# Two cross-attention layers, a ternary feed-forward and a routed expert layer

A Trainium2 kernel in raw Bass, and a series of changes to it. Each change is traced through the code, then its result is given.

The kernel runs each engine's own instruction stream through the same phases: a first cross-attention (`attn0`), a feed-forward (`ffn0`), a second cross-attention (`attn1`), routing, and an expert layer over sorted 128-row blocks. `staged` unrolls the first and last sequences and loops over pairs in between; within one iteration an engine works on several sequences at once, named `nxt`, `far`, `fur`, `prv` and `old`. In `attn0`, PE writes projections and scores to PSUM banks, VectorE adds biases and reduces, ScalarE copies, exponentiates and spreads K into `k_diag`, and GpSimd makes the low parts of Q and K, shifts scores and scales probabilities. Hand-overs are counted semaphores: a producer raises one by a fixed amount per sequence, head group or block, and a consumer waits for the count that its index implies, both before reading and before reusing a buffer. In the expert phase SP loads blocks into four slots of `rows_n` and `rows_x`, and GpSimd scatters the results back to the output.

## The inputs

The reference program's inputs, by name, type and shape:

~~~text
x: float32 [32, 128, 128]
ctx_1024: float32 [32, 120, 128]
fside_Bx16xSxS2_0: float32 [32, 16, 128, 120]
mask_Bx1xSxS2_ik1: int32 [32, 1, 128, 120]
g_xattn: float32 [2]
g_ffn: float32 [2]
L0_xattn_Wq: float32 [128, 128]
L0_xattn_bq: float32 [128]
L0_xattn_Wk: float32 [128, 128]
L0_xattn_bk: float32 [128]
L0_xattn_Wv: float32 [128, 128]
L0_xattn_bv: float32 [128]
L0_xattn_Wo: float32 [128, 128]
L0_xattn_bo: float32 [128]
L0_ffn_w_up: float32 [512, 128]
L0_ffn_w_down: float32 [128, 512]
L1_xattn_Wq: float32 [128, 1024]
L1_xattn_Wk: float32 [128, 1024]
L1_xattn_Wv: float32 [128, 1024]
L1_xattn_Wo: float32 [1024, 128]
L1_ffn_w_gate: float32 [128, 8]
L1_ffn_b_gate: float32 [8]
L1_ffn_W1: float32 [8, 128, 512]
L1_ffn_b1: float32 [8, 512]
L1_ffn_W2: float32 [8, 512, 128]
L1_ffn_b2: float32 [8, 128]
~~~

## The kernel

This version passes the check below. Parts that the changes do not touch are left out, as marked.

~~~python
from contextlib import ExitStack
import concourse.bass as bass
from concourse import mybir
F32 = mybir.dt.float32
F32R = mybir.dt.float32r
BF16 = mybir.dt.bfloat16
I32 = mybir.dt.int32
ALU = mybir.AluOpType
ACT = mybir.ActivationFunctionType
AX_X = mybir.AxisListType.X
H = 16
HB = 4
NB = H // HB
LN_EPS = 1e-5
RMS_EPS = 1e-8
MASKED = -1.0e30
def at_least(eng, sem, value):
    if not isinstance(value, int) or value > 0:
        eng.wait_ge(sem, value)
def live(k, n):
    return not isinstance(k, int) or 0 <= k < n
def staged(eng, n, body, ahead=1):
    end = (n - ahead) // 2
    for it in range(max(-ahead, -2), 4):
        body(it, it // 2, it % 2)
    with eng.Fori(2, end) as pair:
        body(pair * 2, pair, 0)
        body(pair * 2 + 1, pair, 1)
    for it in range(end * 2, n + 2):
        body(it, it // 2, it % 2)
def staged_slots(eng, n, body):
    for it in range(-1, 4):
        body(it, it // 4, it % 4)
    turns = (n - 1) // 4
    with eng.Fori(1, turns) as turn:
        for k in range(4):
            body(turn * 4 + k, turn, k)
    for it in range(4 * turns, n + 2):
        body(it, it // 4, it % 4)
def build(nc, x, ctx_in, bias, mask, g_xattn, g_ffn, Wq0, bq0, Wk0, bk0, Wv0, bv0, Wo0, bo0, w_up, w_down,
          Wq1, Wk1, Wv1, Wo1, w_gate, b_gate, W1, b1, W2, b2, out):
    B, L, D = x.shape
    S = ctx_in.shape[1]
    HD0 = Wq0.shape[1] // H
    HD1 = Wq1.shape[1] // H
    F = w_up.shape[0]
    FC = F // 128
# ... lines 48 to 51 left out
    E, _, M = W1.shape
    MC = M // 128
# ... lines 54 to 56 left out
    NT = B * L
    BLOCKS = NT // 128 + E - 1
    GATE, TOKEN, REC = 2 * D, 2 * D + 1, 2 * D + 2
    stack = ExitStack()
    with stack:
        def sb(name, shape, dt=F32):
            return stack.enter_context(nc.sbuf_tensor(name, shape, dt))
        def sem(name):
            return stack.enter_context(nc.semaphore(name))
        bank = [stack.enter_context(nc.psum_tensor(f"bank{i}", [128, 512], F32)) for i in range(8)]
# ... lines 67 to 180 left out
        sorted_rows = nc.dram_tensor("sorted_rows", [BLOCKS * 128, REC], F32, kind="Internal").ap()
# ... lines 182 to 224 left out
        def bcast(row, n):
            return row.rearrange("(o d) -> o d", o=1).to_broadcast([n, row.shape[0]])
        block = stack.enter_context(nc.Block())
        @block.sync
        def _(sp):
            def load_x(it, par):
                at_least(sp, a["ln"], it - 1)
                sp.dma_start(xs[:, bass.ds(it, 1), :].rearrange("l o d -> l (o d)"),
                             x[bass.ds(it, 1), :, :].rearrange("o l d -> (o l) d")).then_inc(x0_in[par], 16)
            def load_ctx0(it, par):
                at_least(sp, a["xcT_pe"], it - 1)
                sp.dma_start(ctx_tok[:, par, :], ctx_in[bass.ds(it, 1), :, :].rearrange("o s d -> (o s) d")
                             ).then_inc(ctx0_in[par], 16)
            def load_seq(it, par):
                if live(it + 1, B) and not (isinstance(it, int) and it == 0):
                    load_ctx0(it + 1, 1 - par)
                at_least(sp, a["mask"], it - 1)
                sp.dma_start(mask_i[:, par, :], mask[bass.ds(it, 1), 0, :, :].rearrange("o l s -> (o l) s")).then_inc(mask_in[par], 16)
                for j in range(NB):
                    at_least(sp, a["biased"], NB * (it - 2) + j + 1)
# ... lines 245 to 268 left out
            sp.dma_start(sorted_rows.rearrange("(j p) c -> p j c", p=128),
                         blank[:].unsqueeze(1).to_broadcast([128, BLOCKS, REC])).then_inc(blanked, 16)
            with sp.Fori(1, B // 2 - 1) as pair:
                load_seq(pair * 2, 0)
# ... lines 273 to 283 left out
            def load_ctx(it, par):
                at_least(sp, c["xcT_pe"], it - 1)
                sp.dma_start(ctx_tok[:, par, :], ctx_in[bass.ds(it, 1), :, :].rearrange("o s d -> (o s) d")).then_inc(ctx1_in[par], 16)
            sp.wait_ge(a["xcT_pe"], B)
            load_ctx(0, 0)
            load_ctx(1, 1)
            with sp.Fori(1, B // 2) as pair:
                load_ctx(pair * 2, 0)
                load_ctx(pair * 2 + 1, 1)
            sp.wait_ge(c["p_pe"], NB * B)
            sp.dma_start(b1_t[:], bcast(b1.rearrange("e m -> (e m)"), 128)).then_inc(late_in, 16)
            sorted_blocks = sorted_rows.rearrange("(j p) c -> j p c", p=128)
            def load_rows(it, use, slot):
                if live(it, BLOCKS):
                    at_least(sp, ex["xT_pe"], it - 3)
                    sp.wait_ge(ro["placed"], 16 * B)
                    sp.dma_start(rows_n[:, slot, :], sorted_blocks[bass.ds(it, 1), :, 0:D].rearrange("o p c -> (o p) c")
                                 ).then_inc(rows_in[slot], 16)
                late, late_slot = it - 2, (slot + 2) % 4
                if live(late, BLOCKS):
                    at_least(sp, rows_out[late_slot], (use + (slot - 2) // 4) * 16)
                    sp.wait_ge(ro["placed"], 16 * B)
                    sp.dma_start(rows_x[:, late_slot, :], sorted_blocks[bass.ds(late, 1), :, D:REC].rearrange("o p c -> (o p) c")
                                 ).then_inc(x_in[late_slot], 16)
            for it in range(8):
                load_rows(it, it // 4, it % 4)
            with sp.Fori(2, BLOCKS // 4) as turn:
                for k in range(4):
                    load_rows(turn * 4 + k, turn, k)
            for it in range(BLOCKS // 4 * 4, BLOCKS + 2):
                load_rows(it, it // 4, it % 4)
        W_ALL = 16 * 6
        @block.gpsimd
        def _(pool):
            with nc.allow_non_contiguous_dma(reason="two 512-byte vectors laid along partitions"):
                for t in range(3):
                    pool.dma_start(bq0_col[R1 * t:R1 * t + R1, :], bq0.rearrange("(j r) -> r j", r=R1)).then_inc(g_in, 16)
                    pool.dma_start(bk0_col[R1 * t:R1 * t + R1, :], bk0.rearrange("(j r) -> r j", r=R1)).then_inc(g_in, 16)
            pool.dma_start(gates[:, 0:2], bcast(g_xattn, 128)).then_inc(g_in, 16)
            pool.dma_start(gates[:, 2:4], bcast(g_ffn, 128)).then_inc(g_in, 16)
            pool.memset(ones[:], 1.0).then_inc(consts_set, 1)
            pool.memset(ident[:], 1.0).then_inc(consts_set, 1)
# ... lines 326 to 335 left out
            pool.memset(blank[:, 0:TOKEN], 0.0).then_inc(ro["tables"], 1)
            pool.memset(blank[:, TOKEN:REC].bitcast(I32), 1 << 30).then_inc(ro["tables"], 1)
            pool.memset(before[:], 1.0).then_inc(ro["tables"], 1)
            pool.memset(before_e[:], 1.0).then_inc(ro["tables"], 1)
# ... lines 340 to 345 left out
            pool.iota(experts[:], pattern=[[0, B], [1, E]], base=0, channel_multiplier=0,
                      allow_small_or_imprecise_dtypes=True).then_inc(ro["tables"], 1)
            pool.iota(block_rows[:], pattern=[[128, B]], base=0, channel_multiplier=0,
                      allow_small_or_imprecise_dtypes=True).then_inc(ro["tables"], 1)
            pool.iota(block_no[:], pattern=[[1, BLOCKS]], base=0, channel_multiplier=0,
                      allow_small_or_imprecise_dtypes=True).then_inc(ro["tables"], 1)
            pool.iota(rec[:, :, TOKEN:REC].bitcast(I32), pattern=[[128, B]], base=0, channel_multiplier=1
                      ).then_inc(ro["tables"], 1)
            def inv_std(it, par, s):
                pool.wait_ge(s["stats"], 2 * it + 2)
                at_least(pool, s["ln"], it - 1)
                pool.tensor_tensor(rstd[:, par:par + 1], mv[:, par, 1:2], powers[:, 3:4], ALU.add).then_inc(s["rstd"], 1)
                pool.wait_ge(s["rstd"], 2 * it + 1)
                pool.tensor_tensor(rstd[:, par:par + 1], rstd[:, par:par + 1], powers[:, 1:2], ALU.pow
                                   ).then_inc(s["rstd"], 1)
            def attn0(it, half, par):
                nxt, fur = it + 1, it + 3
                def alone_after_last():
                    if live(it - 1, B):
                        pool.wait_ge(a["normed"], NB * it)
                    else:
                        pool.wait_ge(a["rstd"], 2 * it + 6)
                def shift(j):
                    s = sc[:, par, HB * j:HB * j + HB, :]
                    pool.wait_ge(a["max"], NB * it + j + 1)
                    pool.tensor_tensor(s, s, mx[:, par, HB * j:HB * j + HB].unsqueeze(2).to_broadcast([L, HB, S]),
                                       ALU.subtract).then_inc(a["shifted"], 1)
                if live(nxt, B):
                    k_low = k_st[R1:2 * R1]
                    pool.wait_ge(a["k_hi"], nxt + 1)
                    alone_after_last()
                    pool.tensor_tensor(k_low, k_f32[R1:2 * R1], k_low.bitcast(F32), ALU.subtract).then_inc(a["k_lo"], 1)
                    pool.wait_ge(a["k_lo"], nxt + 1)
                if live(it, B):
                    shift(1)
                    shift(2)
                if live(nxt, B):
                    q_low = q_st[2 * R1:R3, 1 - par]
                    pool.wait_ge(a["q_hi"], nxt + 1)
                    pool.wait_ge(a["k_lo"], nxt + 1)
                    if live(it, B):
                        pool.wait_ge(a["shifted"], 2 * it + 2)
                    pool.tensor_tensor(q_low, q_f32[2 * R1:R3], q_low.bitcast(F32), ALU.subtract).then_inc(a["q_lo"], 1)
                    pool.wait_ge(a["q_lo"], nxt + 1)
                if live(fur, B):
                    inv_std(fur, 1 - par, a)
                if live(it, B):
                    for j in range(NB):
                        scale_probs(it, par, j, a)
            def scale_probs(it, par, j, s):
                p = sc[:, par, HB * j:HB * j + HB, :]
                pool.wait_ge(s["rden"], NB * it + j + 1)
                pool.tensor_tensor(p, p, rden[:, par, HB * j:HB * j + HB].unsqueeze(2).to_broadcast([L, HB, S]),
                                   ALU.mult).then_inc(s["normed"], 1)
            inv_std(0, 0, a)
            staged(pool, B, attn0, ahead=3)
            def powers_of_var(s, with_root):
                pool.wait_ge(s["var"], 7)
                pool.tensor_tensor(tmp_all[:, 4, :], tmp_all[:, 3, :], powers[:, 1:2].to_broadcast([128, B]), ALU.pow
                                   ).then_inc(s["pow"], 1)
                if with_root:
                    pool.tensor_tensor(tmp_all[:, 5, :], tmp_all[:, 2, :], powers[:, 0:1].to_broadcast([128, B]), ALU.pow
                                       ).then_inc(s["pow"], 1)
            powers_of_var(f, True)
            def ffn_rms(it, half, par):
                if live(it - 1, B):
                    pool.wait_ge(f["sq"], it)
                    at_least(pool, f["eps"], it - 2)
                    pool.tensor_tensor(rms[:, 1 - par:2 - par], ssq[:, 1 - par:2 - par], powers[:, 0:1], ALU.pow
                                       ).then_inc(f["rms"], 1)
            staged(pool, B, ffn_rms)
            powers_of_var(c, False)
            def attn1(it, half, par):
                if live(it, B):
                    for j in range(NB):
                        scale_probs(it, par, j, c)
# ... lines 422 to 426 left out
            for b in range(B):
                pool.indirect_dma_start(out=sorted_rows, out_offset=bass.IndirectOffsetOnAxis(ap=place[:, b:b + 1], axis=0),
                                        in_=rec[:, b, :], in_offset=None, bounds_check=BLOCKS * 128 - 1, oob_is_err=False
                                        ).then_inc(ro["placed"], 16)
            out_rows = out.rearrange("b l d -> (b l) d")
            def store_rows(it, use, slot):
                old = it - 2
                oslot = (slot + 2) % 4
                if live(old, BLOCKS):
                    pool.wait_ge(ex["y"], old + 1)
                    at_least(pool, ex["idle"], old)
                    pool.tensor_tensor(idle[:], powers[:, 0:1], powers[:, 0:1], ALU.add).then_inc(ex["idle"], 1)
                    pool.indirect_dma_start(out=out_rows,
                                            out_offset=bass.IndirectOffsetOnAxis(
                                                ap=rows_x[:, oslot, TOKEN - D:REC - D].bitcast(I32), axis=0),
                                            in_=y_out[:, oslot, :], in_offset=None, bounds_check=NT - 1, oob_is_err=False
                                            ).then_inc(rows_out[oslot], 16)
            staged_slots(pool, BLOCKS, store_rows)
            for n in range(4):
                pool.wait_ge(rows_out[n], 16 * ((BLOCKS - n + 3) // 4))
        @block.tensor
        def _(pe):
            pe.wait_ge(consts_set, 6)
            def attn0(it, half, par):
# ... lines 451 to 454 left out
                def transpose_probs(j):
                    if live(prv, B):
                        pe.wait_ge(a["normed"], NB * prv + j + 1)
                        at_least(pe, a["prT"], NB * prv + j - 1)
                        for n in range(HB):
                            mm = pe.transpose(bank[4 + j % 2][0:S, n * L:n * L + L], sc[:, npar, HB * j + n, :], ident[:])
                        mm.then_inc(a["t_pe"], 1)
                def scores(j):
                    if live(it, B):
                        b_ = bank[j % 2][:, 0:HB * S].rearrange("p (h s) -> p h s", h=HB)
                        at_least(pe, a["biased"], NB * it + j - 1)
                        if j == 0:
                            pe.wait_ge(a["mask"], it + 1)
                            pe.wait_ge(a["q_lo"], it + 1)
                            pe.wait_ge(a["k_diag"], HB * it + HB)
                        pe.matmul(b_, ident_bf[:], mask_b[:, par, :].unsqueeze(1).to_broadcast([L, HB, S]),
                                  start=True, stop=False)
                        pe.matmul(b_, q_st[:, par, j, :], k_diag[:, par, HB * j:HB * j + HB, :], start=False, stop=True
                                  ).then_inc(a["s_pe"], 1)
                scores(0)
                transpose_probs(0)
                if live(nxt, B):
                    at_least(pe, a["v"], nxt)
                    for j in range(NB):
                        mm = pe.matmul(bank[3][0:R3, j * L:j * L + L], wq0_st[:, j, :, :].rearrange("p t r -> p (t r)"), xT,
                                       start=(j == 0), stop=(j == NB - 1), skip_group_check=True)
                    mm.then_inc(a["q_pe"], 1)
                scores(1)
                transpose_probs(1)
                scores(2)
                transpose_probs(2)
                scores(3)
                transpose_probs(3)
                if live(far, B):
                    pe.wait_ge(a["ln"], far + 1)
                    pe.wait_ge(ctx0_in[par], half * 16 + 32)
                    at_least(pe, a["k_f32"], far)
                    pe.transpose(bank[2][:, 0:L], xn[:, par, :], ident[:])
                    pe.transpose(bank[2][:, L:L + S], ctx_tok[:, par, :], ident[0:S, 0:S]).then_inc(a["xcT_pe"], 1)
                if live(nxt, B):
                    pe.wait_ge(a["q_f32"], nxt + 1)
                    pe.matmul(bank[3][0:S, 0:H * HD0], cT, wv0[:], start=True, stop=False)
                    pe.matmul(bank[3][0:S, 0:H * HD0], ones[0:1, 0:S], bv0_row[:], start=False, stop=True
                              ).then_inc(a["v_pe"], 1)
                if live(old, B):
                    pe.wait_ge(a["oT"], old + 1)
                    at_least(pe, a["x"], old)
                    pe.matmul(bank[7][:, 0:D], o0T[:], wo0[:], start=True, stop=False)
                    pe.matmul(bank[7][:, 0:D], ones[0:1, 0:L], bo0_row[:], start=False, stop=True).then_inc(a["y_pe"], 1)
                if live(far, B):
                    pe.wait_ge(a["xcT"], far + 1)
                    for j in range(NB):
                        mm = pe.matmul(bank[2][0:R3, j * S:j * S + S], wk0_st[:, j, :, :].rearrange("p t r -> p (t r)"),
                                       xcT[:, par, L:L + S], start=(j == 0), stop=(j == NB - 1), skip_group_check=True)
                    mm.then_inc(a["k_pe"], 1)
                if live(prv, B):
                    pe.wait_ge(a["prT"], NB * prv + NB)
                    pe.wait_ge(a["v"], prv + 1)
                    at_least(pe, a["oT"], prv)
                    for h in range(H):
                        mm = pe.matmul(bank[6][:, 0:L], v0[:, npar, h, :], prT[:, h, :], start=(h == 0), stop=(h == H - 1))
                    mm.then_inc(a["pv_pe"], 1)
            pe.wait_ge(wvo0_in, 64)
            pe.wait_ge(weights_set, 1)
            staged(pe, B, attn0, ahead=3)
            pe.wait_ge(a["x"], B)
            pe.wait_ge(w_in, W_ALL)
# ... lines 522 to 555 left out
            def ffn0(it, half, par):
                nxt, prv, old = it + 1, it - 1, it - 2
                npar = 1 - par
                if live(it, B):
                    pe.wait_ge(f["xT"], it + 1)
                    at_least(pe, f["gel"], it - 1)
                    pe.matmul(bank[par][:, 0:F].rearrange("l (c f) -> l c f", c=FC), xcT[:, par, 0:L], upT, start=True, stop=True).then_inc(f["up_pe"], 1)
                if live(nxt, B):
                    pe.wait_ge(f["ln"], nxt + 1)
                    at_least(pe, f["xT"], nxt - 1)
                    pe.transpose(bank[4 + npar][:, 0:L], xn[:, npar, :], ident[:]).then_inc(f["xT_pe"], 1)
                if live(old, B):
                    pe.wait_ge(f["gelT"], old + 1)
# ... lines 569 to 584 left out
                def transpose_probs(j):
                    pe.wait_ge(c["normed"], NB * prv + j + 1)
                    at_least(pe, c["prT"], NB * prv + j - 1)
                    for n in range(HB):
                        mm = pe.transpose(bank[2 + j % 2][0:S, n * L:n * L + L], sc[:, npar, HB * j + n, :], ident[:])
                    mm.then_inc(c["p_pe"], 1)
                def scores(j):
                    pe.wait_ge(c["u"], NB * it + j + 1)
                    at_least(pe, c["shifted"], NB * it + j - 1)
                    hi, lo = xcT_hi[:, par, 0:L], xcT_lo[:, par, 0:L]
                    uh = u_hi[:, par, HB * j:HB * j + HB, :].rearrange("p h s -> p (h s)")
                    ul = u_lo[:, par, HB * j:HB * j + HB, :].rearrange("p h s -> p (h s)")
                    b_ = bank[j % 2][:, 0:HB * S]
                    pe.matmul(b_, hi, uh, start=True, stop=False)
                    pe.matmul(b_, hi, ul, start=False, stop=False)
                    pe.matmul(b_, lo, uh, start=False, stop=True).then_inc(c["s_pe"], 1)
                def project_u(j):
                    at_least(pe, c["u"], NB * nxt + j)
                    for n in range(HB):
                        mm = pe.matmul(bank[4][:, n * S:n * S + S], kq1[:, HB * j + n, :], xcT[:, npar, L:L + S],
                                       start=(n == 0), stop=(n == HB - 1), skip_group_check=True)
                    mm.then_inc(c["u_pe"], 1)
                def project_w(j):
                    at_least(pe, c["w"], NB * it + j)
                    hi, lo = xcT_hi[:, par, L:L + S], xcT_lo[:, par, L:L + S]
                    vh = vo1_hi[:, HB * j:HB * j + HB, :].rearrange("p h n -> p (h n)")
                    vl = vo1_lo[:, HB * j:HB * j + HB, :].rearrange("p h n -> p (h n)")
                    b_ = bank[5][0:S, :]
                    pe.matmul(b_, hi, vh, start=True, stop=False)
                    pe.matmul(b_, hi, vl, start=False, stop=False)
                    pe.matmul(b_, lo, vh, start=False, stop=True).then_inc(c["w_pe"], 1)
# ... lines 616 to 665 left out
            pe.matmul(bank[5][:, 0:B * E].rearrange("p (e b) -> p b e", e=E), ones_bf[0:B, :], seq_before[:], start=False, stop=True)
            pe.matmul(bank[6][:, 0:E], ones_bf[0:B, :], seq_count[:], start=True, stop=True).then_inc(ro["pe"], 1)
            def expert(it, use, slot):
                nxt, prv, old = it + 1, it - 1, it - 2
                par = slot % 2
                npar = 1 - par
                nslot = (slot + 1) % 4
                if live(it, BLOCKS):
                    e = pe.value_load(block_e[0:1, bass.ds(it, 1)], min_val=0, max_val=E - 1)
                    pe.wait_ge(ex["xT"], it + 1)
                    at_least(pe, ex["hid"], it - 1)
                    pe.matmul(bank[par][:, 0:M], rowT[:, par, :], w1_t[:, bass.ds(e * M, M)], start=True, stop=True
                              ).then_inc(ex["up_pe"], 1)
                if live(nxt, BLOCKS):
                    pe.wait_ge(rows_in[nslot], (use + (slot + 1) // 4) * 16 + 16)
                    at_least(pe, ex["xT"], nxt - 1)
                    pe.transpose(bank[4 + npar][:, 0:128], rows_n[:, nslot, :], ident[:]).then_inc(ex["xT_pe"], 1)
                if live(old, BLOCKS):
                    e = pe.value_load(block_e[0:1, bass.ds(old, 1)], min_val=0, max_val=E - 1)
                    pe.wait_ge(ex["hidT"], old + 1)
                    at_least(pe, ex["y2"], old - 1)
                    for n in range(MC):
                        mm = pe.matmul(bank[6 + par][:, 0:D], hidT[:, par, n, :], w2_t[:, bass.ds(e * (MC * D) + n * D, D)],
                                       start=(n == 0), stop=(n == MC - 1))
                    mm.then_inc(ex["y_pe"], 1)
                if live(prv, BLOCKS):
                    pe.wait_ge(ex["hid"], prv + 1)
                    at_least(pe, ex["hidT"], prv - 1)
                    for n in range(MC):
                        mm = pe.transpose(bank[2 + npar][:, n * 128:n * 128 + 128], hid[:, npar, n * 128:n * 128 + 128],
                                          ident[:])
                    mm.then_inc(ex["t_pe"], 1)
            pe.wait_ge(ro["blocks"], 1)
            staged_slots(pe, BLOCKS, expert)
        @block.scalar
        def _(act):
            act.wait_ge(g_in, 16 * 8)
            act.activation(tg[:], gates[:], ACT.Tanh).then_inc(tanh_set, 1)
            def attn0(it, half, par):
                nxt, far, prv = it + 1, it + 2, it - 1
                npar = 1 - par
                def copy_probs(j):
                    act.wait_ge(a["t_pe"], NB * prv + j + 1)
                    at_least(act, a["pv_pe"], prv)
                    act.copy(prT[:, HB * j:HB * j + HB, :].rearrange("p h l -> p (h l)"), bank[4 + j % 2][0:S, :]
                             ).then_inc(a["prT"], 1)
                def exponent(j):
                    if j in (1, 2):
                        p = sc[:, par, HB * j:HB * j + HB, :]
                        act.wait_ge(a["shifted"], 2 * it + j)
                        act.activation(p, p, ACT.Exp).then_inc(a["exp"], 1)
                    else:
                        act.wait_ge(a["neg_max"], 2 * it + 1 + j // 3)
                        for h in range(HB * j, HB * j + HB):
                            p = sc[:, par, h, :]
                            e = act.activation(p, p, ACT.Exp, bias=neg_max[:, par, h:h + 1])
                        e.then_inc(a["exp"], 1)
                def spread_k(n):
                    act.wait_ge(a["k_lo"], nxt + 1)
                    at_least(act, a["s_pe"], NB * (nxt - 1))
                    act.mul(k_diag[:, npar].rearrange("p (j n) s -> p n j s", n=HB)[:, n], k_st.bitcast(F32),
                            own_head[0:R3, n:n + 1]).then_inc(a["k_diag"], 1)
                if live(prv, B):
                    copy_probs(0)
                if live(it, B):
                    exponent(0)
                if live(prv, B):
                    copy_probs(1)
                if live(nxt, B):
                    act.wait_ge(a["q_f32"], nxt + 1)
                    at_least(act, a["s_pe"], NB * (nxt - 1))
                    act.copy(q_st[:, npar], q_f32).then_inc(a["q_hi"], 1)
                if live(prv, B):
                    copy_probs(2)
                    copy_probs(3)
                if live(far, B):
                    act.wait_ge(a["xcT_pe"], far + 1)
                    at_least(act, a["v_pe"], far - 1)
                    act.copy(xcT[:, par, :], bank[2][:, 0:L + S]).then_inc(a["xcT"], 1)
                if live(it, B):
                    exponent(1)
                if live(nxt, B):
                    spread_k(0)
                if live(it, B):
                    exponent(2)
                if live(nxt, B):
                    spread_k(1)
                    spread_k(2)
                if live(it, B):
                    exponent(3)
                if live(nxt, B):
                    spread_k(3)
                if live(far, B):
                    act.wait_ge(a["k_f32"], far + 1)
                    at_least(act, a["k_diag"], HB * far)
                    act.copy(k_st, k_f32).then_inc(a["k_hi"], 1)
                if live(prv, B):
                    act.wait_ge(a["pv_pe"], prv + 1)
                    at_least(act, a["y_pe"], prv)
                    act.copy(o0T[:], bank[6][:, 0:L]).then_inc(a["oT"], 1)
                if live(nxt, B):
                    act.wait_ge(a["v_pe"], nxt + 1)
                    at_least(act, a["pv_pe"], nxt - 1)
                    act.copy(v0_diag[npar], bank[3][0:S, 0:H * HD0].rearrange("s (h d) -> s h d", h=H)
                             ).then_inc(a["v"], 1)
            act.wait_ge(consts_set, 6)
            act.wait_ge(padded, 2)
            staged(act, B, attn0, ahead=3)
            act.wait_ge(prep_pe, 1)
            for w, b_ in ((wq1T, 1), (wk1T, 3), (wv1T, 5)):
                for n in range(2):
                    act.copy(w[:, 4 * n:4 * n + 4, :].rearrange("p c d -> p (c d)"), bank[b_ + n][:]).then_inc(prep_a, 1)
            act.wait_ge(prep_pe, 3)
            act.copy(upT, bank[1][:].rearrange("p (c d) -> p c d", c=FC)).then_inc(prep_a, 1)
            act.mul(downT, bank[2][:].rearrange("p (c d) -> p c d", c=FC), tg[:, 2:3]).then_inc(prep_a, 1)
            act.wait_ge(prep_pe, 4)
# ... lines 782 to 790 left out
            def ffn0(it, half, par):
                nxt, prv = it + 1, it - 1
                npar = 1 - par
                if live(nxt, B):
                    act.wait_ge(f["xT_pe"], nxt + 1)
                    at_least(act, f["up_pe"], nxt - 1)
                    act.copy(xcT[:, npar, 0:L], bank[4 + npar][:, 0:L]).then_inc(f["xT"], 1)
                if live(it, B):
                    act.wait_ge(f["up_pe"], it + 1)
# ... lines 800 to 802 left out
                if live(prv, B):
                    act.wait_ge(f["t_pe"], prv + 1)
                    at_least(act, f["y_pe"], prv - 1)
                    act.copy(gelT[:, npar, :, :].rearrange("p c l -> p (c l)"), bank[2 + npar][:]).then_inc(f["gelT"], 1)
            staged(act, B, ffn0)
            def attn1(it, half, par):
                nxt, far, prv = it + 1, it + 2, it - 1
                npar = 1 - par
                def copy_probs(j):
                    act.wait_ge(c["p_pe"], NB * prv + j + 1)
                    at_least(act, c["y_pe"], prv)
                    act.copy(prT[:, HB * j:HB * j + HB, :].rearrange("p h l -> p (h l)"), bank[2 + j % 2][0:S, :]
                             ).then_inc(c["prT"], 1)
                def exponent(j):
                    p = sc[:, par, HB * j:HB * j + HB, :]
                    act.wait_ge(c["shifted"], NB * it + j + 1)
                    act.activation(p, p, ACT.Exp).then_inc(c["exp"], 1)
                def high_u(j):
                    act.wait_ge(c["u_pe"], NB * nxt + j + 1)
                    at_least(act, c["s_pe"], NB * (nxt - 2) + j + 1)
                    act.copy(u_hi[:, npar, HB * j:HB * j + HB, :].rearrange("p h s -> p (h s)"),
                             bank[4][:, 0:HB * S]).then_inc(c["u_hi"], 1)
# ... lines 825 to 840 left out
            def route(it, half, par):
                nxt = it + 1
                npar = 1 - par
                if live(nxt, B):
                    act.wait_ge(ro["xT_pe"], nxt + 1)
                    at_least(act, ro["l_pe"], nxt - 1)
                    act.copy(xcT[:, npar, 0:L], bank[npar][:, 0:L]).then_inc(ro["xT"], 1)
# ... lines 848 to 865 left out
        def _(dve):
# ... lines 867 to 871 left out
            dve.wait_ge(g_in, 16 * 8)
            dve.tensor_scalar(bq0_col[0:R3, :], bq0_col[0:R3, :], SCALE0, None, ALU.mult).then_inc(chained, 1)
            dve.wait_ge(consts_set, 5)
            dve.reduce_sum(own_part[0:R3], ident[0:R3, 0:R3].rearrange("p (t n d) -> p t n d", t=3, n=HB), AX_X
                           ).then_inc(padded, 1)
            dve.wait_ge(padded, 1)
            dve.reduce_sum(own_head[0:R3], own_part[0:R3].rearrange("p t n -> p n t"), AX_X).then_inc(padded, 1)
            dve.wait_ge(tanh_set, 1)
            dve.wait_ge(wvo0_in, 64)
# ... lines 881 to 884 left out
            def all_scales(s, rows_done, with_rms):
                me, mo, ve, vo = (stats_all[:, :, n] for n in (1, 4, 2, 5))
                t = [tmp_all[:, n, :] for n in range(6)]
                dve.wait_ge(rows_done, B)
                dve.tensor_tensor(t[0], me, mo, ALU.add).then_inc(s["var"], 1)
                dve.tensor_tensor(t[1], me, mo, ALU.subtract).then_inc(s["var"], 1)
                dve.tensor_tensor(t[2], ve, vo, ALU.add).then_inc(s["var"], 1)
                dve.wait_ge(s["var"], 3)
                dve.tensor_scalar(mean_all[:], t[0], 0.5, None, ALU.mult).then_inc(s["var"], 1)
# ... lines 894 to 898 left out
                dve.wait_ge(s["var"], 6)
                dve.tensor_scalar(t[3], t[2], LN_EPS, None, ALU.add).then_inc(s["var"], 1)
                if not with_rms:
                    dve.wait_ge(s["pow"], 1)
                    dve.tensor_copy(scale_all[:], t[4]).then_inc(s["scale"], 1)
                else:
                    dve.wait_ge(s["pow"], 2)
                    dve.tensor_tensor(t[0], t[5], t[4], ALU.mult).then_inc(s["scale"], 1)
                    dve.wait_ge(s["scale"], 1)
                    dve.tensor_scalar(t[1], t[0], RMS_EPS, None, ALU.add).then_inc(s["scale"], 1)
                    dve.wait_ge(s["scale"], 2)
                    dve.reciprocal(t[0], t[1]).then_inc(s["scale"], 1)
                    dve.wait_ge(s["scale"], 3)
                    dve.tensor_tensor(scale_all[:], t[0], t[4], ALU.mult).then_inc(s["scale"], 1)
            def seq_rows(k):
                return xs[:, bass.ds(k, 1), :].rearrange("l o d -> l (o d)")
            def normalise_all(k, par, s, transposed):
                at_least(dve, s[transposed], k - 1)
                dve.wait_ge(s["scale"], 4 if s is f else 1)
                dve.tensor_scalar(xn[:, par, :], seq_rows(k), mean_all[:, bass.ds(k, 1)], scale_all[:, bass.ds(k, 1)],
                                  ALU.subtract, ALU.mult).then_inc(s["ln"], 1)
            def stats_of(k, s):
                dve.wait_ge(s["x"], k + 1)
                dve.bn_stats(stats_all[:, bass.ds(k, 1), :].rearrange("l o n -> l (o n)"), seq_rows(k)
                             ).then_inc(s["row_stats"], 1)
            def denominators(it, par, j, s):
                cols = slice(HB * j, HB * j + HB)
                dve.wait_ge(s["exp"], NB * it + j + 1)
                dve.reduce_sum(den[:, par, cols], sc[:, par, cols, :], AX_X).then_inc(s["den"], 1)
            def reciprocals(it, par, j, s):
                cols = slice(HB * j, HB * j + HB)
                dve.wait_ge(s["den"], NB * it + j + 1)
                dve.reciprocal(rden[:, par, cols], den[:, par, cols]).then_inc(s["rden"], 1)
            def row_stats(it, par, s):
                dve.bn_stats(stats[:], xs[:, bass.ds(it, 1), :].rearrange("l o d -> l (o d)")).then_inc(s["stats"], 1)
                dve.wait_ge(s["stats"], 2 * it + 1)
                dve.memset(settle[:], 0.0)
                dve.bn_aggr(mv[:, par, :], stats[:]).then_inc(s["stats"], 1)
            def normalise(it, par, s, transposed, ready, scale):
                at_least(dve, s[transposed], it - 1)
                dve.wait_ge(s["stats"], 2 * it + 2)
                dve.wait_ge(ready[0], ready[1] * it + ready[1])
                dve.tensor_scalar(xn[:, par, :], xs[:, bass.ds(it, 1), :].rearrange("l o d -> l (o d)"),
                                  mv[:, par, 0:1], scale[:, par:par + 1], ALU.subtract, ALU.mult).then_inc(s["ln"], 1)
            def attn0(it, half, par):
                nxt, far, fur, old = it + 1, it + 2, it + 3, it - 2
                npar = 1 - par
                def add_bias(j):
                    if live(it, B):
                        s = sc[:, par, HB * j:HB * j + HB, :]
                        dve.wait_ge(bias_in[par][j], half * 16 + 16)
                        at_least(dve, a["t_pe"], NB * (it - 2) + j + 1)
                        dve.wait_ge(a["s_pe"], NB * it + j + 1)
                        dve.tensor_tensor(s, bank[j % 2][:, 0:HB * S].rearrange("p (h s) -> p h s", h=HB),
                                          bias_t[:, par, HB * j:HB * j + HB, :], ALU.add).then_inc(a["biased"], 1)
                        dve.wait_ge(a["biased"], NB * it + j + 1)
                        dve.reduce_max(mx[:, par, HB * j:HB * j + HB], s, AX_X).then_inc(a["max"], 1)
                        if j not in (1, 2):
                            cols = slice(HB * j, HB * j + HB)
                            at_least(dve, a["exp"], NB * (it - 2) + j + 1)
                            dve.wait_ge(a["max"], NB * it + j + 1)
                            dve.tensor_scalar(neg_max[:, par, cols], mx[:, par, cols], -1.0, None, ALU.mult
                                              ).then_inc(a["neg_max"], 1)
                def sums(j):
                    if live(it, B):
                        denominators(it, par, j, a)
                def inverses(j):
                    if live(it, B):
                        reciprocals(it, par, j, a)
                add_bias(0)
                if live(nxt, B):
                    dve.wait_ge(a["q_pe"], nxt + 1)
                    at_least(dve, a["q_lo"], nxt)
                    dve.tensor_tensor(q_f32, bank[3][0:R3, :].rearrange("p (j l) -> p j l", j=NB),
                                      bq0_col[0:R3, :].unsqueeze(2).to_broadcast([R3, NB, L]), ALU.add).then_inc(a["q_f32"], 1)
                add_bias(1)
                if live(fur, B):
                    dve.wait_ge(x0_in[npar], half * 16 + (32 + 16 * par))
                    row_stats(fur, npar, a)
                add_bias(2)
                sums(0)
                add_bias(3)
                inverses(0)
                sums(1)
                if live(nxt, B):
                    additive_mask(nxt, half + par, npar)
                inverses(1)
                sums(2)
                if live(fur, B):
                    normalise(fur, npar, a, "xcT_pe", (a["rstd"], 2), rstd)
                inverses(2)
                if live(old, B):
                    dve.wait_ge(a["y_pe"], old + 1)
                    dve.tensor_tensor(seq_rows(old), bank[7][:, 0:D], seq_rows(old), ALU.add).then_inc(a["x"], 1)
                if live(far, B):
                    dve.wait_ge(a["k_pe"], far + 1)
                    at_least(dve, a["k_lo"], far)
                    dve.tensor_tensor(k_f32, bank[2][0:R3, 0:NB * S].rearrange("p (j s) -> p j s", j=NB),
                                      bk0_col[0:R3, :].unsqueeze(2).to_broadcast([R3, NB, S]), ALU.add).then_inc(a["k_f32"], 1)
                sums(3)
                if live(old, B):
                    stats_of(old, a)
                inverses(3)
            def additive_mask(it, half, par):
                at_least(dve, a["s_pe"], NB * (it - 1))
                dve.wait_ge(mask_in[par], half * 16 + 16)
                dve.tensor_scalar(mask_b[:, par, :], mask_i[:, par, :], 0.0, MASKED, ALU.is_equal, ALU.mult
                                  ).then_inc(a["mask"], 1)
            dve.wait_ge(x0_in[0], 16)
            row_stats(0, 0, a)
            normalise(0, 0, a, "xcT_pe", (a["rstd"], 2), rstd)
# ... lines 1010 to 1021 left out
            for m, (w, t) in enumerate(((up_raw, tern_a), (down_raw, tern_b))):
# ... lines 1023 to 1029 left out
                dve.wait_ge(tern_set, 4 + 4 * m)
                dve.tensor_tensor(t, t, w, ALU.add).then_inc(prep_v, 1)
            for k, (r, n) in enumerate(((0, 0), (0, 1), (1, 0), (1, 1))):
                dve.wait_ge(prep_a, 13 + k)
# ... lines 1034 to 1037 left out
            def ffn0(it, half, par):
# ... lines 1039 to 1042 left out
                if live(old, B):
                    dve.wait_ge(f["rms"], old + 1)
                    at_least(dve, f["rrms"], old)
                    dve.tensor_scalar(rms_eps[:], rms[:, par:par + 1], RMS_EPS, None, ALU.add).then_inc(f["eps"], 1)
                    dve.wait_ge(f["eps"], old + 1)
                    at_least(dve, f["x"], old)
                    dve.reciprocal(rrms[:], rms_eps[:]).then_inc(f["rrms"], 1)
                if live(prv, B):
                    dve.wait_ge(f["gel"], prv + 1)
                    at_least(dve, f["rms"], prv - 1)
                    dve.tensor_tensor_reduce(out=gel2[:], in0=gel[:, npar, :], in1=gel[:, npar, :], scale=1.0 / F, scalar=0.0,
                                             op0=ALU.mult, op1=ALU.add, accum_out=ssq[:, npar:npar + 1]).then_inc(f["sq"], 1)
                if live(old, B):
                    dve.wait_ge(f["rrms"], old + 1)
                    dve.wait_ge(f["y_pe"], old + 1)
                    dve.scalar_tensor_tensor(out=seq_rows(old), in0=bank[6 + par][:, 0:D], scalar=rrms[:],
                                             in1=seq_rows(old), op0=ALU.mult, op1=ALU.add).then_inc(f["x"], 1)
                    stats_of(old, f)
            normalise_all(0, 0, f, "xT_pe")
# ... lines 1062 to 1075 left out
                def low_u(j):
                    cols = slice(HB * j, HB * j + HB)
                    dve.wait_ge(c["u_hi"], NB * nxt + j + 1)
                    dve.tensor_tensor(u_lo[:, npar, cols, :].rearrange("p h s -> p (h s)"), bank[4][:, 0:HB * S],
                                      u_hi[:, npar, cols, :].rearrange("p h s -> p (h s)").bitcast(F32), ALU.subtract
                                      ).then_inc(c["u"], 1)
# ... lines 1082 to 1202 left out
_INS = ['x', 'ctx_1024', 'fside_Bx16xSxS2_0', 'mask_Bx1xSxS2_ik1', 'g_xattn', 'g_ffn', 'L0_xattn_Wq', 'L0_xattn_bq',
# ... lines 1204 to 1206 left out
def kernel(**inputs):
# ... lines 1208 to 1212 left out
    for name in _INS:
        arr = np.ascontiguousarray(inputs[name])
        arrays[f"in_{name}"] = arr
        args.append(nc.dram_tensor(f"in_{name}", arr.shape, mybir.dt.from_np(arr.dtype), kind="ExternalInput").ap())
    out = nc.dram_tensor("out_x", inputs["x"].shape, F32, kind="ExternalOutput").ap()
# ... lines 1218 to 1221 left out
~~~

## The check

Each version is built for the chip and then run in the instruction-level simulator with its race detector on. The run must end, and the outputs must be finite and agree with the reference within bounds. A version can fail by a data race (a PSUM bank conflict among them), a semaphore race, a deadlock, NaN or inf, wrong values, a read of memory that it has not written, or a refusal by the build. The simulator fills memory that was never written with NaN and refuses most reads of bytes that still belong to an earlier tile.

## Change 1, to the kernel above

~~~diff
--- before.py
+++ after.py
@@ -965,6 +965,11 @@
                 def inverses(j):
                     if live(it, B):
                         reciprocals(it, par, j, a)
+                if live(nxt, B):
+                    dve.wait_ge(a["k_pe"], nxt + 1)
+                    at_least(dve, a["k_lo"], nxt)
+                    dve.tensor_tensor(k_f32, bank[2][0:R3, 0:NB * S].rearrange("p (j s) -> p j s", j=NB),
+                                      bk0_col[0:R3, :].unsqueeze(2).to_broadcast([R3, NB, S]), ALU.add).then_inc(a["k_f32"], 1)
                 add_bias(0)
                 if live(nxt, B):
                     dve.wait_ge(a["q_pe"], nxt + 1)
@@ -990,11 +995,6 @@
                 if live(old, B):
                     dve.wait_ge(a["y_pe"], old + 1)
                     dve.tensor_tensor(seq_rows(old), bank[7][:, 0:D], seq_rows(old), ALU.add).then_inc(a["x"], 1)
-                if live(far, B):
-                    dve.wait_ge(a["k_pe"], far + 1)
-                    at_least(dve, a["k_lo"], far)
-                    dve.tensor_tensor(k_f32, bank[2][0:R3, 0:NB * S].rearrange("p (j s) -> p j s", j=NB),
-                                      bk0_col[0:R3, :].unsqueeze(2).to_broadcast([R3, NB, S]), ALU.add).then_inc(a["k_f32"], 1)
                 sums(3)
                 if live(old, B):
                     stats_of(old, a)
~~~

The change moves the VectorE add that writes `k_f32` from late in one iteration of `attn0`, for `far`, to the start of the following one, for `nxt`. Two things are to be checked: whether ScalarE's wait on `a["k_f32"]` before the `k_st` copy can always be met without a cycle, and whether PE's transposes into `bank[2]` stay behind the add that reads it.

In iteration it ScalarE waits for `a["k_f32"]` at it + 3, the add that VectorE now issues at the head of iteration it + 1. To get there VectorE finishes iteration it, which needs ScalarE's `a["exp"]` up to `NB * it + 4`; `exponent(3)` stands before the `k_st` copy. GpSimd's iteration it needs `a["k_hi"]` at it + 2, raised in ScalarE's iteration it - 1, as is the `o0T` behind `a["y_pe"]`. The add itself waits for PE's K projection in iteration it, behind an `xcT` copy that also precedes the `k_st` copy. No wait leads back to that copy.

`a["k_f32"]` still rises once per sequence, in order. PE's `at_least(pe, a["k_f32"], far)` therefore means that adds 0 to far - 1 are complete, and add far - 1 is the reader of the projection that the transposes overwrite. VectorE issues it at the head of iteration it, served by PE's iteration it - 1. `k_f32` is rewritten only after `a["k_lo"]` reaches `nxt`: GpSimd's subtraction, itself behind `a["k_hi"]`, has then read it.

Verdict: it passes the check.

Result: the version passed the check.

## Change 2, to the kernel above

~~~diff
--- before.py
+++ after.py
@@ -294,23 +294,20 @@
             sp.dma_start(b1_t[:], bcast(b1.rearrange("e m -> (e m)"), 128)).then_inc(late_in, 16)
             sorted_blocks = sorted_rows.rearrange("(j p) c -> j p c", p=128)
             def load_rows(it, use, slot):
-                if live(it, BLOCKS):
-                    at_least(sp, ex["xT_pe"], it - 3)
-                    sp.wait_ge(ro["placed"], 16 * B)
-                    sp.dma_start(rows_n[:, slot, :], sorted_blocks[bass.ds(it, 1), :, 0:D].rearrange("o p c -> (o p) c")
-                                 ).then_inc(rows_in[slot], 16)
-                late, late_slot = it - 2, (slot + 2) % 4
-                if live(late, BLOCKS):
-                    at_least(sp, rows_out[late_slot], (use + (slot - 2) // 4) * 16)
-                    sp.wait_ge(ro["placed"], 16 * B)
-                    sp.dma_start(rows_x[:, late_slot, :], sorted_blocks[bass.ds(late, 1), :, D:REC].rearrange("o p c -> (o p) c")
-                                 ).then_inc(x_in[late_slot], 16)
-            for it in range(8):
-                load_rows(it, it // 4, it % 4)
-            with sp.Fori(2, BLOCKS // 4) as turn:
+                at_least(sp, ex["xT_pe"], it - 3)
+                sp.wait_ge(ro["placed"], 16 * B)
+                sp.dma_start(rows_n[:, slot, :], sorted_blocks[bass.ds(it, 1), :, 0:D].rearrange("o p c -> (o p) c")
+                             ).then_inc(rows_in[slot], 16)
+                at_least(sp, rows_out[slot], use * 16)
+                sp.wait_ge(ro["placed"], 16 * B)
+                sp.dma_start(rows_x[:, slot, :], sorted_blocks[bass.ds(it, 1), :, D:REC].rearrange("o p c -> (o p) c")
+                             ).then_inc(x_in[slot], 16)
+            for it in range(4):
+                load_rows(it, 0, it)
+            with sp.Fori(1, BLOCKS // 4) as turn:
                 for k in range(4):
                     load_rows(turn * 4 + k, turn, k)
-            for it in range(BLOCKS // 4 * 4, BLOCKS + 2):
+            for it in range(BLOCKS // 4 * 4, BLOCKS):
                 load_rows(it, it // 4, it % 4)
         W_ALL = 16 * 6
         @block.gpsimd
@@ -736,8 +733,23 @@
                     at_least(act, a["s_pe"], NB * (nxt - 1))
                     act.copy(q_st[:, npar], q_f32).then_inc(a["q_hi"], 1)
                 if live(prv, B):
+                    copy_probs(1)
+                if live(it, B):
+                    exponent(0)
+                if live(prv, B):
                     copy_probs(2)
                     copy_probs(3)
+                if live(nxt, B):
+                    spread_k(0)
+                if live(it, B):
+                    exponent(1)
+                if live(nxt, B):
+                    spread_k(1)
+                    spread_k(2)
+                if live(it, B):
+                    exponent(2)
+                if live(nxt, B):
+                    spread_k(3)
                 if live(far, B):
                     act.wait_ge(a["xcT_pe"], far + 1)
                     at_least(act, a["v_pe"], far - 1)
~~~

The change makes `load_rows` fetch a block's `rows_n` and `rows_x` in the same step, and inserts `copy_probs(1)`, `exponent(0)` to `exponent(2)` and the `spread_k` calls before ScalarE's `xcT` copy. Two things are to be checked: whether SP's wait on `rows_out[slot]` can always be met with later `rows_n` loads queued behind it, and whether each group of `sc` is exponentiated exactly once per sequence.

At step it SP issues `rows_n` for block it, then waits for `rows_out[slot]` at `use * 16`, whose latest part is the scatter of block it - 4. That scatter needs `ex["y"]` at it - 3. PE issues block it - 4's second matmul in iteration it - 2, after transposing block it - 1, whose rows SP requested one step earlier. The `rows_n` loads queued behind the wait start at block it + 1, so this wait can be met.

`exponent(0)` remains above the `q_st` copy and is called again below it; `exponent(1)` and `exponent(2)` also occur twice. Three groups of `sc` would be exponentiated twice, from it = 0 on.

The doubled `spread_k` is met first, since at it = -1 `nxt` = 0 is already live. Both calls of `spread_k(0)` write the same elements of `k_diag`. Each waits for `a["k_lo"]` at 1, which covers ScalarE's stream only up to the `k_st` copy of it = -2; the `a["s_pe"]` bound is -4 and emits no wait. Nothing orders the second write after the first: a data race. The bytes are equal, unlike those of the double `Exp`.

Verdict: it fails with a data race.

Result: the version failed with a data race.

~~~text
RaceCondition: Single-core race (core 0)
WRITE(u_hi) without proper synchronization with prior op WRITE(u_hi) which is Activation instruction #5, but this WRITE is only synchronized with Activation instructions through #3.
Prior Instruction I-3949 : ACT Activation wait:S[a_k_lo]>=1 out=[dt.float32r@u_hi_set:[[3840, 96], [480, 4], [1, 120]]] in=[dt.float32@u_lo_set+1024:[[3840, 96], [1, 480]], 0, dt.float32@own_head_set:[[4, 96], [1, 1]], 0] func=ActivationFunctionType.Identity  update:S[a_k_diag]++1
Current Instruction I-3959 : ACT Activation wait:S[a_k_lo]>=1 out=[dt.float32r@u_hi_set:[[3840, 96], [480, 4], [1, 120]]] in=[dt.float32@u_lo_set+1024:[[3840, 96], [1, 480]], 0, dt.float32@own_head_set:[[4, 96], [1, 1]], 0] func=ActivationFunctionType.Identity  update:S[a_k_diag]++1
~~~

## Change 3, to the kernel above

~~~diff
--- before.py
+++ after.py
@@ -294,23 +294,20 @@
             sp.dma_start(b1_t[:], bcast(b1.rearrange("e m -> (e m)"), 128)).then_inc(late_in, 16)
             sorted_blocks = sorted_rows.rearrange("(j p) c -> j p c", p=128)
             def load_rows(it, use, slot):
-                if live(it, BLOCKS):
-                    at_least(sp, ex["xT_pe"], it - 3)
-                    sp.wait_ge(ro["placed"], 16 * B)
-                    sp.dma_start(rows_n[:, slot, :], sorted_blocks[bass.ds(it, 1), :, 0:D].rearrange("o p c -> (o p) c")
-                                 ).then_inc(rows_in[slot], 16)
-                late, late_slot = it - 2, (slot + 2) % 4
-                if live(late, BLOCKS):
-                    at_least(sp, rows_out[late_slot], (use + (slot - 2) // 4) * 16)
-                    sp.wait_ge(ro["placed"], 16 * B)
-                    sp.dma_start(rows_x[:, late_slot, :], sorted_blocks[bass.ds(late, 1), :, D:REC].rearrange("o p c -> (o p) c")
-                                 ).then_inc(x_in[late_slot], 16)
-            for it in range(8):
-                load_rows(it, it // 4, it % 4)
-            with sp.Fori(2, BLOCKS // 4) as turn:
+                at_least(sp, ex["xT_pe"], it - 3)
+                sp.wait_ge(ro["placed"], 16 * B)
+                sp.dma_start(rows_n[:, slot, :], sorted_blocks[bass.ds(it, 1), :, 0:D].rearrange("o p c -> (o p) c")
+                             ).then_inc(rows_in[slot], 16)
+                at_least(sp, rows_out[slot], use * 16)
+                sp.wait_ge(ro["placed"], 16 * B)
+                sp.dma_start(rows_x[:, slot, :], sorted_blocks[bass.ds(it, 1), :, D:REC].rearrange("o p c -> (o p) c")
+                             ).then_inc(x_in[slot], 16)
+            for it in range(4):
+                load_rows(it, 0, it)
+            with sp.Fori(1, BLOCKS // 4) as turn:
                 for k in range(4):
                     load_rows(turn * 4 + k, turn, k)
-            for it in range(BLOCKS // 4 * 4, BLOCKS + 2):
+            for it in range(BLOCKS // 4 * 4, BLOCKS):
                 load_rows(it, it // 4, it % 4)
         W_ALL = 16 * 6
         @block.gpsimd
~~~

The change drops the two-block lag in `load_rows`, so that each step loads `rows_n` and `rows_x` of the same block, and adjusts the loop bounds to match. Two things are to be checked: whether the wait on `rows_out[slot]` for `use * 16` covers the last use of that `rows_x` slot, and whether that wait can always be met with later `rows_n` loads queued behind it.

GpSimd's `store_rows` scatters one block per step and adds 16 to `rows_out[oslot]`. Blocks it - 4, it - 8 and so on used the slot before block it, which makes `it // 4` = `use` of them. At it = 9, slot 1, `use` is 2: the wait for 32 covers blocks 1 and 5. The scatter takes its offsets from `rows_x`, and its full 16 arrives once its data has landed, so the scatter is done with the slot. The old code held back each `rows_x` load with the same count, `late // 4` times 16, so readers of `rows_x` in the lines left out are guarded as before. The loops run 0 to 3, then 4 to `BLOCKS // 4 * 4` - 1, then up to `BLOCKS` - 1: each block is loaded once.

At it = 8 SP issues `rows_n` for block 8 and then waits for `rows_out[0]` at 32, the scatter of block 4. GpSimd's `store_rows(6)` needs `ex["y"]` at 5. PE's `expert(6)` multiplies block 6, transposes block 7 and then makes block 4's second product. Rows 6 and 7 were requested at steps 6 and 7, before the wait; the `rows_n` loads behind it start at block 9. `ex["xT_pe"]` at it - 3 likewise frees the `rows_n` slot after block it - 4.

Verdict: it passes the check.

Result: the version passed the check.
